# A change to a kernel

A Trainium2 kernel in raw Bass. Each change is traced through the code before it is run; then its result is given, and at the end why.

## The inputs

From the reference program:

~~~python
kernel_name = 'mk_decoder_preln_d1_seqx_r4_4fdc66'
~~~

The reference program's inputs, by name, type and shape:

~~~text
x: float32 [16, 256, 256]
ctx_1024: float32 [16, 77, 256]
L0_attn_W: float32 [256, 768]
L0_xattn_Wq: float32 [256, 256]
L0_xattn_bq: float32 [256]
L0_xattn_Wk: float32 [256, 256]
L0_xattn_bk: float32 [256]
L0_xattn_Wv: float32 [256, 256]
L0_xattn_bv: float32 [256]
L0_ffn_Wfc_s: float32 [256, 1024]
L0_ffn_bfc_s: float32 [1024]
L0_ffn_Wproj_s: float32 [1024, 256]
L0_ffn_bproj_s: float32 [256]
L0_ffn_Wr: float32 [256, 8]
L0_ffn_Wfc: float32 [8, 256, 1024]
L0_ffn_bfc: float32 [8, 1024]
L0_ffn_Wproj: float32 [8, 1024, 256]
L0_ffn_bproj: float32 [8, 256]
~~~

## The kernel

This version passes the check below. Parts that the changes do not touch are left out, as marked.

~~~python
from contextlib import ExitStack
import concourse.bass as bass
from concourse import mybir
F32 = mybir.dt.float32
F16 = mybir.dt.float16
I32 = mybir.dt.int32
U32 = mybir.dt.uint32
ALU = mybir.AluOpType
ACT = mybir.ActivationFunctionType
AX = mybir.AxisListType
ds = bass.ds
P = 128
LN_EPS = 1e-5
ATTN_EPS = 1e-6
W_SCALE = 256.0
A_SCALE = 16.0
UNSCALE = 1.0 / (W_SCALE * A_SCALE)
LAG = 4
SLOTS = 4
def decoder_layer(nc, x, ctx_in, attn_w, wq_in, bq_in, wk_in, bk_in, wv_in, bv_in,
                  fc_s, bfc_s, proj_s, bproj_s, wr_in, fc, bfc, proj, bproj, out):
    B, S, D = x.shape
    CK = ctx_in.shape[1]
    E, _, H = fc.shape
    T = B * S
    TB = S // P
    TILES = T // P
    DK = D // P
    FC = H // P
    BLK = S
    NSH = T // BLK
    FULL = (2 * T - E * (BLK - 1) + BLK - 1) // BLK
    HALF = 2 * T // P + E - 1 - FULL * TB
    NRT = FULL + HALF
    NBLK = NSH + NRT
    ROW_TILES = FULL * TB + HALF
    ROW = D + E + 1
    HALVES = 2 * (E + 1)
    SCALE = float(D) ** -0.5 / (A_SCALE * A_SCALE)
    assert 2 * E == NSH
    PADS = 3
    SEND_FROM, SEND_BLOCKS = 5, 10
    PAD_STEPS = (ROW_TILES + PADS * TB - 1) // (PADS * TB)
    assert FULL == 25 and HALF == 21 and PAD_STEPS < B
    assert S == 256 and D == 256 and H == 1024 and CK <= P
    rows_dram = nc.dram_tensor("rows_by_expert", [PAD_STEPS * PADS * TB * P, ROW], F32).ap()
    rows16_dram = rows_dram.bitcast(F16)[:, 0:2 * D]
    x2_dram = nc.dram_tensor("x2_residual", [T, D], F32).ap()
    def tiles_in(n):
        return TB if n < FULL else 1
    def rows_of(n):
        first = n * BLK if n < FULL else FULL * BLK + (n - FULL) * P
        return slice(first, first + tiles_in(n) * P)
    def sent(n):
        return sum(tiles_in(m) for m in range(n)) * 16
    def tiles_of(ap, b):
        return ap.rearrange("(b t p) n -> b p t n", t=TB, p=P)[ds(b, 1)].rearrange("b p t n -> p (b t) n")
    out_rows = out.rearrange("b s d -> (b s) d")
    x_rows = x.rearrange("b s d -> (b s) d")
    with ExitStack() as stack:
        def sb(name, shape, dt):
            return stack.enter_context(nc.sbuf_tensor(name, shape, dt))
        def pb(name, shape, dt=F32):
            return stack.enter_context(nc.psum_tensor(name, shape, dt))
        def sem(name):
            return stack.enter_context(nc.semaphore(name))
# ... lines 67 to 69 left out
        rows16 = rows[:, :, :].bitcast(F16)
        rows_i = rows[:, :, :].bitcast(I32)
        stage1 = sb("stage_w1", [P, 1024], F32)
        stage2 = sb("stage_w2", [P, 4, 256], F32)
# ... lines 74 to 96 left out
        top_f = sb("top_experts", [P, TILES, 2], F32)
        dest = sb("dest_rows", [P, 2, TILES], I32)
        blk_expert = sb("block_expert", [P, NRT], I32)
        MW = ROW - D
        FW = MW * TB + 512 + 1024 + 512 + 1024 + 1024 + 256
        fbuf = sb("expert_buffers", [P, FW], F32)
        at = [0]
        def cut(n):
            at[0] += n
            return fbuf[:, at[0] - n:at[0]]
# ... lines 107 to 112 left out
        b2blk = cut(256)
        meta = cut(MW * TB).rearrange("p (t w) -> p t w", t=TB)
        gate = [sb(f"gate{i}", [P, TB], F32) for i in range(2)]
        token = [sb(f"token{i}", [P, TB], I32) for i in range(SLOTS)]
        def words(w, first, halves):
            return w[:, first * 2048:(first + halves) * 2048].bitcast(F32)
# ... lines 119 to 121 left out
        def lend(n, pattern=None, **dims):
            for r in regions:
                if r[2] - r[1] >= n:
                    r[1] += n
                    ap = r[0][:, r[1] - n:r[1]]
                    return ap.rearrange(pattern, **dims) if pattern else ap
            raise ValueError("no room")
        proj16 = lend(DK * 3 * D).bitcast(F16).rearrange("p (k l n) -> p k l n", k=DK, l=2)
# ... lines 130 to 164 left out
        def scratch(n):
            route[0][1] += n
            assert route[0][1] <= route[0][2]
            return scratch_words[:, route[0][1] - n:route[0][1]]
        TE = TILES * E
        def te(ap):
            return ap.rearrange("p (t e) -> p t e", e=E)
# ... lines 172 to 174 left out
        iota_te = te(scratch(TE))
        iota_i = scratch(TE).bitcast(I32)
        dlog = scratch(TILES)
        edlog = scratch(TILES)
# ... lines 179 to 188 left out
        dest_f = scratch(2 * TILES).rearrange("p (j t) -> p j t", j=2)
        count_i = scratch(E).bitcast(I32)
        nfull_i = scratch(E).bitcast(I32)
        nfull = scratch(E)
        ones_e = scratch(E)
# ... lines 194 to 196 left out
        rest = scratch(E)
        rest_i = scratch(E).bitcast(I32)
        nhalf_i = scratch(E).bitcast(I32)
        nhalf = scratch(E)
        half_end = scratch(E)
# ... lines 202 to 205 left out
        iota_blk = scratch(FULL)
        iota_blk_i = scratch(FULL).bitcast(I32)
        blk_f = scratch(NRT)
        bank0 = pb("bank0", [P, 512])
# ... lines 210 to 214 left out
        qps = bank3[:, :].rearrange("p (k n) -> p k n", k=DK)
        ctxT_ps = bank7[:, 0:DK * CK].rearrange("p (k n) -> p k n", k=DK)
        k2T_ps = bank7[:, 256:256 + DK * CK].rearrange("p (k n) -> p k n", k=DK)
        row_ps = bank7[:, 256 + DK * CK:256 + DK * CK + CK]
        v2_ps = bank7[:, 0:D]
        sc_ps = bank7[:, 0:TB * CK].rearrange("p (t n) -> p t n", t=TB)
        pT_ps = bank7[:, 0:S]
        pv_ps = bank0[:, :].rearrange("p (t n) -> p t n", t=TB)
        lg_ps = bank6[:, 0:TB * E].rearrange("p (t n) -> p t n", t=TB)
        wT_ps = [bank7[:, :].rearrange("p (k n) -> p k n", k=DK), bank6[:, :].rearrange("p (k n) -> p k n", k=DK)]
        fold_ps = bank7[:, :].rearrange("p (k n) -> p k n", k=DK)
        cols_ps = bank6[:, 0:2 * DK + 1]
        biasT_ps = bank0[:, 0:NB1 + 2 * DK]
        count_ps = bank6[:, :].rearrange("p (j n) -> p j n", j=2)
        hid = [bank_st[:, 0, :], bank_st[:, 1, :], bank3[:, :], bank7[:, :]]
        ysum = [bank_kv[:, c, :].rearrange("p (t n) -> p t n", t=TB) for c in range(2)]
        s = {}
        for name in ("proj_loaded0 proj_loaded1 proj_hi proj_lo const_loaded x_loaded ctx_loaded w1_loaded w2_loaded "
                     "x2_stored pads_stored ones_set ident_set pow_set biasT_done bias_ready sixteen_set wr_hi wr_ready "
                     "sums_step stats_step var_ready rstd_ready xn1_ready xn2_ready xn3_ready "
                     "hi1_ready hi2_ready hi3_ready lo1_ready lo2_ready lo3_ready turned1 turned2 turned3 "
                     "kv_done q_done expk_ready v_copied expq_ready reluk_ready reluq_ready kfeat_ready qfeat_ready "
                     "state_done state_copied attn_done z_step x1_ready "
                     "wkT_done wqT_done wkT_copied wqT_copied fold_done cols_done fold_ready "
                     "ctxT_done ctxT_copied k2v2_done key_hi key_ready v2_ready "
                     "scores_done smax_step smax_ready p_ready rinv_ready pT_done pT_copied pv_done x2_ready "
                     "logits_done logits_copied max_step top_step top_ready w1_hi w2_hi w1_lo w2_lo "
                     "route_step route_iota exp_gate counts_done picked_ready routed rows_sent "
                     "up_done gelu_done g_hi g_ready down_done y_read y_ready "
                     "meta_taken carried meta_loaded xT_loaded0 xT_loaded1 x2blk_loaded b2_loaded "
                     "y_stored0 y_stored1 y_added y_part").split():
            s[name] = sem(name)
        block = stack.enter_context(nc.Block())
        def live(b):
            return not isinstance(b, int) or 0 <= b < B
        def got(eng, name, b):
            eng.wait_ge(s[name], b + 1)
        def got_if(eng, name, b):
            if isinstance(b, int):
                b = min(b, B - 1)
                if b < 0:
                    return
            eng.wait_ge(s[name], b + 1)
        def apart(eng):
            eng.wait_ge(s["ones_set"], 1)
        def steps(eng, step, first, end):
            for i in range(-2, first):
                step(i)
            with eng.Fori(first, end) as i:
                step(i)
            for i in range(end, B + LAG + 1):
                step(i)
        def half_of(i):
            return 2 * E + i if isinstance(i, int) and i in (0, 1) else None
        def stream(eng, body):
            body(0, 0, False, None)
            for G in range(1, NSH):
                body(G, G % 2, False, "shared")
            body(NSH, 0, True, "shared", slot=0, nth=1)
            for n in range(1, NRT):
                body(NSH + n, n % 2, True, "routed", slot=n % SLOTS, nth=n // 2 + 1)
        def width(G):
            return P * tiles_in(G - NSH)
        FIRST_HALF = NSH + FULL
        LAG_FULL, LAG_HALF = 2, 6
        def is_last(G):
            return isinstance(G, int) and G == NBLK - 1
        def next_kind(G, routed):
            if is_last(G):
                return None
            return "routed" if routed or (isinstance(G, int) and G == NSH - 1) else "shared"
        w1_half = fc.rearrange("e (k p) f -> (e k) p f", p=P)
        w2_half = proj.rearrange("e (h c p) n -> (e h) p c n", p=P, c=4)
        @block.sync
        def _(sp):
            def load(dst, src):
                sp.dma_start(dst, src).then_inc(s["const_loaded"], 16)
# ... lines 292 to 306 left out
            def load_half(half, before):
                shared = isinstance(half, int) and half >= 2 * E
                a = w1_shared[half - 2 * E] if shared else w1_half[ds(half, 1)].rearrange("a p f -> p (a f)")
                c = w2_shared[half - 2 * E] if shared else w2_half[ds(half, 1)].rearrange("a p c n -> p (a c) n")
                sp.wait_ge(s["w1_lo"], before)
                sp.dma_start(stage1[:, :], a).then_inc(s["w1_loaded"], 16)
                sp.wait_ge(s["w2_lo"], before)
                sp.dma_start(stage2[:, :, :], c).then_inc(s["w2_loaded"], 16)
            def turn_norm(n, b):
                got(sp, f"lo{n + 1}_ready", b)
                got_if(sp, "q_done" if n == 0 else "scores_done", b - 1)
                sp.dma_start_transpose(xnT[n].rearrange("p t l k n -> p (t l k) n"),
                                       halves16[n].rearrange("p t l n -> p (t l n)")).then_inc(s[f"turned{n + 1}"], 16)
            def step(i):
                if isinstance(i, int) and i == 0:
                    sp.wait_ge(s["proj_lo"], 1)
                if (half := half_of(i)) is not None:
                    load_half(half, half - 2 * E)
                if live(i - 2):
# ... lines 326 to 336 left out
                b = i + 3
                if (isinstance(b, int) and 1 <= b < B) or not isinstance(b, int):
                    sp.wait_ge(s["x_loaded"], b * 16)
                    sp.dma_start(rows[:, ds(b * TB, TB), 0:D], tiles_of(x_rows, b)).then_inc(s["x_loaded"], 16)
                if not isinstance(i, int) or 1 <= i <= PAD_STEPS:
                    n = i - 1
                    sp.dma_start(rows_dram.rearrange("(n q p) w -> n p q w", p=P, q=PADS * TB)[ds(n, 1)]
# ... lines 344 to 355 left out
                    sp.dma_start(tiles_of(x2_dram, b), rows[:, ds(b * TB, TB), 0:D])\
                        .then_inc(s["x2_stored"], 16)
            sp.wait_ge(s["pow_set"], 4)
            for i in range(-2, B + LAG + 1):
                step(i)
            sp.wait_ge(s["logits_done"], B)
            sp.wait_ge(s["pads_stored"], PAD_STEPS * 16)
            def load_b2(G, e):
                sp.wait_ge(s["y_read"], G)
                src = bproj_s.rearrange("(a n) -> a n", a=1) if isinstance(e, int) else bproj[ds(e, 1)]
                sp.dma_start(b2blk, src.broadcast_to([P, D])).then_inc(s["b2_loaded"], 16)
            def finish_shared(G, parity):
                got(sp, "y_ready", G)
                sp.dma_start(tiles_of(out_rows, G), ybuf[parity]).then_inc(s[f"y_stored{parity}"], 16)
            def shared_block(G, parity):
                if isinstance(G, int) and G == 0:
                    sp.wait_ge(s["x2_stored"], B * 16)
                else:
                    sp.wait_ge(s["y_ready"], G)
                sp.dma_start(x2blk, tiles_of(x2_dram, G)).then_inc(s["x2blk_loaded"], 16)
                load_b2(G, E)
                if not (isinstance(G, int) and G == 0):
                    finish_shared(G - 1, 1 - parity)
            for G in range(NSH - 1):
                load_half(G, G + 2)
                shared_block(G, G % 2)
            load_half(NSH - 1, NSH + 1)
            sp.wait_ge(s["rows_sent"], 2 * TILES * 16)
            def load_rows(n):
                sp.wait_ge(s["meta_taken"], n)
                sp.dma_start(meta[:, 0:tiles_in(n), :],
                             rows_dram[rows_of(n), D:ROW].rearrange("(t p) w -> p t w", p=P)).then_inc(s["meta_loaded"], 16)
            def load_xT(n):
                if n >= 2:
                    sp.wait_ge(s["up_done"], FC * (n + (NSH - 1)))
                dst = xT[n % 2] if n < FULL else xT_half[n % 2]
                sp.dma_start_transpose(dst.rearrange("p l k n -> p (l k) n"),
                                       rows16_dram[rows_of(n), :]).then_inc(s[f"xT_loaded{n % 2}"], 16)
            def expert_of(n):
                return sp.value_load(blk_expert[0:1, ds(n, 1)], min_val=0, max_val=E - 1)
            load_rows(0)
            shared_block(NSH - 1, (NSH - 1) % 2)
            load_xT(0)
            load_rows(1)
            load_xT(1)
            load_b2(NSH, expert_of(0))
            finish_shared(NSH - 1, (NSH - 1) % 2)
            load_rows(2)
            for n in range(NRT - 2):
                load_xT(n + 2)
                load_b2(n + (1 + NSH), expert_of(n + 1))
                if n + 3 < NRT:
                    load_rows(n + 3)
            load_b2(NRT - 1 + NSH, expert_of(NRT - 1))
        @block.gpsimd
        def _(pool):
            pool.memset(minus_half[:, :], -0.5)
            pool.memset(pad_row, 0.0).then_inc(s["pow_set"], 1)
            pool.memset(ident[:, :], 0.0).then_inc(s["pow_set"], 1)
            pool.memset(earlier[:, :], 1.0).then_inc(s["pow_set"], 1)
            pool.wait_ge(s["pow_set"], 2)
            pool.affine_select(out=ident[:, :], in_=ident[:, :], compare_op=ALU.not_equal, fill=1.0,
                               base=0, pattern=[[-1, P]], channel_multiplier=1).then_inc(s["ident_set"], 1)
            pool.memset(pad_row.bitcast(I32)[:, ROW - 1:ROW], T).then_inc(s["pow_set"], 1)
            pool.wait_ge(s["pow_set"], 3)
            pool.affine_select(out=earlier[:, :], in_=earlier[:, :], compare_op=ALU.is_gt, fill=0.0,
                               base=0, pattern=[[1, P]], channel_multiplier=-1).then_inc(s["ident_set"], 1)
            def convert_lo(half, before):
                pool.wait_ge(s["w1_hi"], before + 1)
                pool.tensor_tensor(w1[:, ds(half * 2048 + 1024, 1024)], stage1[:, :], w1[:, ds(half * 2048, 1024)],
                                   ALU.subtract).then_inc(s["w1_lo"], 1)
            def step(i):
                if (half := half_of(i)) is not None:
                    convert_lo(half, half - 2 * E)
                if not isinstance(i, int) or i < B + LAG - 1:
                    pool.wait_ge(s["var_ready"], i + 3)
                    pool.tensor_tensor(rstd[:, :], var_eps[:, :], minus_half[:, :], ALU.pow)\
                        .then_inc(s["rstd_ready"], 1)
# ... lines 434 to 444 left out
            pool.wait_ge(s["route_iota"], 5)
            pool.wait_ge(s["routed"], 1)
            pool.wait_ge(s["pads_stored"], PAD_STEPS * 16)
            for t in range(TILES):
# ... lines 449 to 453 left out
            last_token = pool.to_reg(T - 1)
            def add_block(n, slot):
                pool.wait_ge(s["y_ready"], n + (NSH + 1))
                pool.wait_ge(s["carried"], n)
                if isinstance(n, int) and n == 0:
                    for parity in range(2):
                        pool.wait_ge(s[f"y_stored{parity}"], NSH // 2 * 16)
                else:
                    pool.wait_ge(s["y_added"], sent(n))
                pool.tensor_tensor(carrier[:, :], minus_half[:, 0:1], minus_half[:, 0:1], ALU.add)\
                    .then_inc(s["carried"], 1)
                for t in range(tiles_in(n)):
                    pool.indirect_dma_start(
                        out=out_rows, out_offset=bass.IndirectOffsetOnAxis(ap=token[slot][:, t:t + 1].bitcast(U32), axis=0),
                        in_=ybuf[slot % 2][:, t, :], in_offset=None, bounds_check=last_token, oob_is_err=False,
                        compute_op=ALU.add).then_inc(s["y_added"], 16)
            for n in range(NRT):
                add_block(n, n % SLOTS)
            pool.wait_ge(s["y_added"], sent(NRT))
        @block.scalar
        def _(act):
            def copy(dst, src, name):
                act.activation(dst, src, ACT.Copy).then_inc(s[name], 1)
            def convert_w1(half, before):
                act.wait_ge(s["w1_loaded"], (before + 1) * 16)
                act.activation(w1[:, ds(half * 2048, 1024)], stage1[:, :], ACT.Copy, scale=W_SCALE)
                act.activation(stage1[:, :], stage1[:, :], ACT.Copy, scale=W_SCALE).then_inc(s["w1_hi"], 1)
            def convert_w2(half, before):
                act.wait_ge(s["w2_loaded"], (before + 1) * 16)
                act.activation(w2[:, ds(half * 2048, 1024)], flat_stage[1], ACT.Copy, scale=W_SCALE)\
                    .then_inc(s["w2_hi"], 1)
            def high(n, b):
                got(act, f"xn{n + 1}_ready", b)
                if not (isinstance(b, int) and b == 0):
                    act.wait_ge(s[f"turned{n + 1}"], 16 * b)
                act.activation(halves16[n][:, :, 0, :], xn[n], ACT.Copy, scale=A_SCALE).then_inc(s[f"hi{n + 1}_ready"], 1)
            def step(i):
                if live(i - 1):
# ... lines 492 to 495 left out
                half = half_of(i)
                if half is not None:
                    convert_w1(half, half - 2 * E)
                if live(i - 3):
# ... lines 500 to 506 left out
                if live(i - 4):
                    b = i - 4
                    got(act, "xn3_ready", b)
                    act.wait_ge(s["x2_stored"], (b + 1) * 16)
                    act.activation(rows16[:, ds(b * TB, TB), 0:D], xn[2], ACT.Copy, scale=A_SCALE)\
                        .then_inc(s["hi3_ready"], 1)
                if half is not None:
                    convert_w2(half, half - 2 * E)
                if live(i):
# ... lines 516 to 519 left out
                    act.activation(kfeat, bank_kv[:, :, 0:D], ACT.Relu, scale=UNSCALE).then_inc(s["reluk_ready"], 1)
                    act.activation(vones[:, :, 0:D], bank_kv[:, :, D:2 * D], ACT.Copy, scale=UNSCALE)\
                        .then_inc(s["v_copied"], 1)
                if live(i - 3):
                    got(act, "pT_done", i - 3)
                    got_if(act, "pv_done", i - 4)
                    copy(probT[0:CK, :], pT_ps[0:CK, :], "pT_copied")
                if live(i + 1) and not (isinstance(i, int) and i == -1):
                    high(0, i + 1)
                if live(i):
# ... lines 530 to 537 left out
                if isinstance(i, int) and i == 0:
                    act.wait_ge(s["biasT_done"], 1)
                    copy(bias_cols[:, :], biasT_ps, "bias_ready")
                    act.wait_ge(s["wkT_done"], 1)
                    copy(wkT, wT_ps[0], "wkT_copied")
                    act.wait_ge(s["wqT_done"], 1)
                    copy(wqT, wT_ps[1], "wqT_copied")
                    act.activation(wr16[:, :, 0, :], wr, ACT.Copy, scale=W_SCALE).then_inc(s["wr_hi"], 1)
                if isinstance(i, int) and i == 1:
                    act.wait_ge(s["fold_done"], 1)
                    act.activation(fold, fold_ps, ACT.Copy, scale=A_SCALE)
                    act.wait_ge(s["cols_done"], 1)
                    act.activation(fold_cols, cols_ps, ACT.Copy, scale=A_SCALE).then_inc(s["fold_ready"], 1)
                    act.wait_ge(s["fold_ready"], 1)
                if live(i - 2):
                    got(act, "k2v2_done", i - 2)
                    for m in range(DK):
                        act.activation(key16[:, m, 0, :], k2T_ps[:, m, :], ACT.Identity, bias=key_bias[:, m:m + 1])
                    act.activation(row16[0:1, 0, :], row_ps[0:1, :], ACT.Identity, bias=row_bias[0:1, :])\
                        .then_inc(s["key_hi"], 1)
            high(0, 0)
            for k in range(DK):
                act.wait_ge(s[f"proj_loaded{k}"], 16)
                act.activation(proj16[:, k, 0, :], flat_stage[k][:, 0:3 * D], ACT.Copy, scale=W_SCALE)\
                    .then_inc(s["proj_hi"], 1)
            for i in range(-2, B + LAG + 1):
                step(i)
            act.wait_ge(s["route_step"], 1)
            act.activation(edlog, dlog, ACT.Exp).then_inc(s["exp_gate"], 1)
            def convert_last(half, w, stage, loaded, done):
                act.wait_ge(s[loaded], (HALVES - 2 * E + half + 1) * 16)
                act.activation(w[:, half * 2048:half * 2048 + 1024], stage, ACT.Copy, scale=W_SCALE).then_inc(s[done], 1)
            def body(G, parity, routed, before, at_start=False, slot=0, prior=None, nth=None):
                e = E
                if routed:
                    e = act.value_load(blk_expert[0:1, ds(G - NSH, 1)], min_val=0, max_val=E - 1)
                for f in range(FC):
                    got(act, "up_done", FC * G + f)
                    c = FC * G + f
                    at = slice(0, width(G))
                    spare = g32[f % 2]
                    if G >= FIRST_HALF:
                        pair = (c - FC * FIRST_HALF) // 2
                        spare = g32[pair % 2]
                        at = slice(f % 2 * P, f % 2 * P + P)
                        if f % 2 == 0:
                            act.wait_ge(s["g_ready"], FC * FIRST_HALF + pair - 1 if pair < 2 else c - 2)
                    elif c >= 2:
                        act.wait_ge(s["g_ready"], c - 1)
                    bias = bias_cols[:, ds(e * FC + f, 1)]
                    act.activation(spare[:, at], hid[c % 4][:, 0:width(G)], ACT.Gelu_apprx_tanh, bias=bias,
                                   scale=UNSCALE).then_inc(s["gelu_done"], 1)
                    if isinstance(G, int) and G < NSH:
                        if f == 2:
                            convert_last(G, w1, stage1[:, :], "w1_loaded", "w1_hi")
                        elif f == 4:
                            convert_last(G, w2, flat_stage[1], "w2_loaded", "w2_hi")
            act.wait_ge(s["logits_done"], B)
            stream(act, body)
        @block.vector
        def _(dve):
            route_count = [0]
            def chain(op, name, count, own=False):
                op.then_inc(s[name], 1)
                if own:
                    apart(dve)
                dve.wait_ge(s[name], count)
            def layer_norm(n, b):
                got_if(dve, f"hi{n + 1}_ready", b - 1)
                if n == 1 and isinstance(b, int) and b == 0:
                    dve.wait_ge(s["cols_done"], 1)
                for t in range(TB):
                    r = rows[:, ds(b * TB + t, 1), 0:D].rearrange("p a n -> p (a n)")
                    op = dve.tensor_scalar(xn[n][:, t, :], r, mv[:, n, t, 0:1],
                                           rstd[:, n * TB + t:n * TB + t + 1], ALU.subtract, ALU.mult)
                op.then_inc(s[f"xn{n + 1}_ready"], 1)
            def low(n, b):
                got(dve, f"hi{n + 1}_ready", b)
                dve.scalar_tensor_tensor(halves16[n][:, :, 1, :], xn[n], A_SCALE, halves16[n][:, :, 0, :],
                                         ALU.mult, ALU.subtract).then_inc(s[f"lo{n + 1}_ready"], 1)
            def split_w2(half, before):
                dve.wait_ge(s["w2_hi"], before + 1)
                dve.scalar_tensor_tensor(w2[:, ds(half * 2048 + 1024, 1024)], flat_stage[1], W_SCALE,
                                         w2[:, ds(half * 2048, 1024)], ALU.mult, ALU.subtract).then_inc(s["w2_lo"], 1)
            def step(i):
                if live(i - 5):
                    got(dve, "logits_done", i - 5)
# ... lines 625 to 651 left out
                if live(i - 5):
# ... lines 653 to 662 left out
                    dve.tensor_copy(top_f[:, ds(b * TB, TB), :], max8_at[:, :, 0:2]).then_inc(s["top_ready"], 1)
                if (half := half_of(i)) is not None:
                    split_w2(half, half - 2 * E)
                if live(i):
                    got(dve, "reluk_ready", i)
                    dve.scalar_tensor_tensor(kfeat, expk, 1.0, kfeat, ALU.min, ALU.add).then_inc(s["kfeat_ready"], 1)
                if live(i + 1) and not (isinstance(i, int) and i == -1):
                    low(0, i + 1)
                if live(i - 3):
# ... lines 672 to 695 left out
                if norms:
                    for n, b in norms:
                        apart(dve)
                        if n == 0:
                            dve.wait_ge(s["x_loaded"], (b + 1) * 16)
                        else:
                            got(dve, "x1_ready" if n == 1 else "x2_ready", b)
                        for t in range(TB):
                            r = rows[:, ds(b * TB + t, 1), 0:D].rearrange("p a n -> p (a n)")
# ... lines 705 to 732 left out
            def then(op):
                route_count[0] += 1
                chain(op, "route_step", route_count[0])
            def over_e(ap):
                return ap.rearrange("p (t a) -> p t a", a=1).broadcast_to([P, TILES, E])
            def over_t(ap):
                return ap.rearrange("p (a e) -> p a e", a=1).broadcast_to([P, TILES, E])
# ... lines 740 to 749 left out
            def route(part):
# ... lines 751 to 795 left out
                elif part == 11:
                    then(dve.tensor_reduce(blk_f, past, AX.X, ALU.add))
                    dve.tensor_scalar(blk_expert[:, :], blk_f, float(E - 1), None, ALU.min)
                    then(dve.tensor_scalar(full_rows, full_end, float(BLK), None, ALU.mult))
                elif part == 12:
                    then(dve.tensor_tensor(base, upto, totals, ALU.subtract))
                    then(dve.scalar_tensor_tensor(
                        base, full_first.rearrange("p (e a) -> p e a", a=1).broadcast_to([P, E, TILES]), float(BLK),
                        base, ALU.mult, ALU.add))
                elif part == 13:
                    then(dve.scalar_tensor_tensor(jump, half_first, float(P), full_rows, ALU.mult, ALU.subtract))
                    then(dve.tensor_scalar(jump, jump, float(FULL * BLK), None, ALU.add))
                    then(dve.tensor_tensor(place, te(count_ps[:, 0, :]), base.rearrange("p e t -> p t e"), ALU.add))
                elif part == 14:
                    then(dve.tensor_tensor(beyond, place, over_t(full_rows), ALU.is_ge))
                elif part == 15:
                    then(dve.tensor_tensor(beyond, beyond, over_t(jump), ALU.mult))
                    then(dve.tensor_tensor(place, place, beyond, ALU.add))
                else:
                    j = (part - 16) // 2
                    if part % 2 == 0:
                        then(dve.tensor_tensor(chosen, place, hot[j], ALU.mult))
                    else:
                        then(dve.tensor_reduce(dest_f[:, j, :], chosen, AX.X, ALU.add))
                    if part == 19:
                        dve.tensor_copy(dest[:, :, :], dest_f).then_inc(s["routed"], 1)
            def evacuate(G, parity, shared, prior=None):
                dve.wait_ge(s["down_done"], FC * (G + 1))
                dve.wait_ge(s["b2_loaded"], 16 * (G + 1))
                if not (isinstance(G, int) and G == 0):
                    if isinstance(G, int) and G in (NSH, NSH + 1):
                        dve.wait_ge(s[f"y_stored{parity}"], 16 * (NSH // 2))
                    elif shared:
                        if not (isinstance(G, int) and G < 2):
                            dve.wait_ge(s[f"y_stored{parity}"], 16 * prior)
                    else:
                        dve.wait_ge(s["y_added"], sent(G - (NSH + 1)))
                if G >= FIRST_HALF:
                    y = ybuf[parity][:, 0, :]
                    chain(dve.scalar_tensor_tensor(y, ysum[parity][:, 0, :], UNSCALE, b2blk, ALU.mult, ALU.add),
                          "y_part", G - FIRST_HALF + 1)
                    dve.scalar_tensor_tensor(y, ysum[parity][:, 1, :], UNSCALE, y, ALU.mult, ALU.add)\
                        .then_inc(s["y_read"], 1)
                    dve.wait_ge(s["y_read"], G + 1)
                    dve.tensor_scalar(y, y, gate[parity][:, 0:1], None, ALU.mult).then_inc(s["y_ready"], 1)
                    return
                for t in range(TB):
                    op = dve.scalar_tensor_tensor(ybuf[parity][:, t, :], ysum[parity][:, t, :], UNSCALE, b2blk,
                                                  ALU.mult, ALU.add)
                op.then_inc(s["y_read"], 1)
                dve.wait_ge(s["y_read"], G + 1)
                if shared:
                    dve.wait_ge(s["x2blk_loaded"], 16 * (G + 1))
                    dve.tensor_tensor(ybuf[parity], ybuf[parity], x2blk, ALU.add).then_inc(s["y_ready"], 1)
                else:
                    for t in range(TB):
                        op = dve.tensor_scalar(ybuf[parity][:, t, :], ybuf[parity][:, t, :], gate[parity][:, t:t + 1], None, ALU.mult)
                    op.then_inc(s["y_ready"], 1)
            def split_last(half, w, stage, ready, done, chunk):
                dve.wait_ge(s[ready], HALVES - 2 * E + half + 1)
                cols = slice(chunk * 512, chunk * 512 + 512)
                op = dve.scalar_tensor_tensor(w[:, half * 2048 + 1024:half * 2048 + 2048][:, cols], stage[:, cols], W_SCALE,
                                              w[:, half * 2048:half * 2048 + 1024][:, cols], ALU.mult, ALU.subtract)
                if chunk == 1:
                    op.then_inc(s[done], 1)
            def body(G, parity, routed, before, at_start=False, slot=-1, prior=None, nth=None):
                for f in range(FC):
                    c = FC * G + f
                    if G < FIRST_HALF:
                        got(dve, "gelu_done", c)
                        if c >= 4:
                            dve.wait_ge(s["down_done"], c - 3)
                        g = gs[f % 4]
                        chain(dve.tensor_scalar(g[:, 0, :], g32[f % 2], A_SCALE, None, ALU.mult), "g_hi", c + 1)
                        dve.scalar_tensor_tensor(g[:, 1, :], g32[f % 2], A_SCALE, g[:, 0, :], ALU.mult, ALU.subtract)\
                            .then_inc(s["g_ready"], 1)
                    elif f % 2 == 1:
                        pair = (c - FC * FIRST_HALF) // 2
                        got(dve, "gelu_done", c)
                        dve.wait_ge(s["down_done"], FC * FIRST_HALF + pair - 3 if pair < 4 else c - 7)
                        g = gs[pair % 4]
                        dve.tensor_scalar(g[:, 0, :], g32[pair % 2], A_SCALE, None, ALU.mult).then_inc(s["g_hi"], 2)
                        dve.wait_ge(s["g_hi"], c + 1)
                        dve.scalar_tensor_tensor(g[:, 1, :], g32[pair % 2], A_SCALE, g[:, 0, :], ALU.mult, ALU.subtract)\
                            .then_inc(s["g_ready"], 2)
                    if G < 5 and f < 4:
                        route(4 * G + f)
                    if f == (2 if G < FIRST_HALF else 5) and G > 0:
                        evacuate(G - 1, 1 - parity, shared=before == "shared", prior=(G - 1) // 2 if isinstance(G, int) else prior)
                    if isinstance(G, int) and G < NSH:
                        if f in (4, 5):
                            split_last(G, w1, stage1[:, :], "w1_hi", "w1_lo", f - 4)
                        elif f == 7 or (f == 6 and G < NSH - 1):
                            for chunk in (0, 1) if G == NSH - 1 else (f - 6,):
                                split_last(G, w2, flat_stage[1], "w2_hi", "w2_lo", chunk)
                    if f == (6 if G < FIRST_HALF else 7) and next_kind(G, routed) == "routed":
                        n = G + (1 - NSH)
                        expert = dve.value_load(blk_expert[0:1, ds(n, 1)], min_val=0, max_val=E - 1)
                        dve.wait_ge(s["meta_loaded"], 16 * (n + 1))
                        if not (isinstance(n, int) and n < SLOTS):
                            dve.wait_ge(s["y_added"], sent(n - (SLOTS - 1)))
                        nt = tiles_in(n)
                        dve.tensor_copy(gate[1 - parity][:, 0:nt],
                                        meta[:, 0:nt, ds(expert, 1)].rearrange("p t a -> p (t a)"))
                        dve.tensor_copy(token[(slot + 1) % SLOTS][:, 0:nt], meta[:, 0:nt, E].bitcast(I32))\
                            .then_inc(s["meta_taken"], 1)
            stream(dve, body)
            evacuate(NBLK - 1, (NBLK - 1) % 2, shared=False)
        @block.tensor
        def _(pe):
            def tile(t):
                return slice(t * P, (t + 1) * P)
            PASSES = ((0, 0), (0, 1), (1, 0))
            def transpose_weight(dst, w):
                for k in range(DK):
                    for m in range(DK):
                        op = pe.transpose(dst[:, m, tile(k)], w[:, k, tile(m)], ident[:, :])
                return op
            def fold_weights():
                pe.wait_ge(s["wkT_copied"], 1)
                pe.wait_ge(s["wqT_copied"], 1)
                for m in range(DK):
                    for k in range(DK):
                        op = pe.matmul(fold_ps[:, m, :], wkT[:, k, tile(m)], wqT[:, k, :], start=k == 0, stop=k == DK - 1)
                op.then_inc(s["fold_done"], 1)
                pe.wait_ge(s["bias_ready"], 1)
                for col, w, bias in ((0, wqT, bk), (DK, wkT, bq)):
                    for m in range(DK):
                        for k in range(DK):
                            pe.matmul(cols_ps[:, col + m:col + m + 1], w[:, k, tile(m)], bias[:, k:k + 1],
                                      start=k == 0, stop=k == DK - 1)
                for k in range(DK):
                    op = pe.matmul(cols_ps[0:1, 2 * DK:2 * DK + 1], bq[:, k:k + 1], bk[:, k:k + 1],
                                   start=k == 0, stop=k == DK - 1)
                op.then_inc(s["cols_done"], 1)
# ... lines 931 to 1040 left out
            for i in range(-2, B + LAG + 1):
                step(i)
            def up(G, parity, e, f):
                c = FC * G + f
                if c >= 4:
                    pe.wait_ge(s["gelu_done"], c - 3)
                for k in range(DK):
                    w_hi, w_lo = (w1[:, ds(e * 4096 + (k * 2048 + part * 1024 + f * P), P)] for part in range(2))
                    if isinstance(G, int) and G < NSH:
                        out_f = hid[f % 4][:, 0:BLK].rearrange("p (t n) -> p t n", t=TB)
                        x_hi, x_lo = (store[:, G, :, l, k, :] for l in range(2))
                    else:
                        out_f = hid[f % 4][:, 0:width(G)]
                        x_hi, x_lo = ((xT if G < FIRST_HALF else xT_half)[parity][:, l, k, :] for l in range(2))
                    pe.matmul(out_f, w_hi, x_hi, start=k == 0, stop=False)
                    pe.matmul(out_f, w_hi, x_lo, start=False, stop=False)
                    op = pe.matmul(out_f, w_lo, x_hi, start=False, stop=k == DK - 1)
                op.then_inc(s["up_done"], 1)
            def down(G, parity, e, f):
                c = FC * G + f
                got(pe, "g_ready", c)
                if f == 0 and not (isinstance(G, int) and G < 2):
                    pe.wait_ge(s["y_read"], G - 1)
                g = gs[f % 4]
                if G >= FIRST_HALF:
                    g = gs[(c - FC * FIRST_HALF) // 2 % 4][:, :, f % 2 * P:f % 2 * P + P]
                    y = bank_kv[:, parity, :].rearrange("p (l n) -> p l n", l=2)
                    both = w2[:, ds(e * 4096 + ((f // 4) * 2048), 2048)].rearrange("p (l n) -> p l n", l=2)
                    both = both[:, :, (f % 4) * 256:(f % 4) * 256 + D]
# ... lines 1070 to 1074 left out
                for t in range(TB):
                    y = ysum[parity][:, t, :]
                    pe.matmul(y, g[:, 0, tile(t)], w_hi, start=f == 0 and t == 0, stop=False, skip_group_check=True)
                    pe.matmul(y, g[:, 0, tile(t)], w_lo, start=False, stop=False, skip_group_check=True)
# ... lines 1079 to 1081 left out
            def down_lagging(d):
                G = d // FC
                down(G, G % 2, experts[G], d % FC)
            def body(G, parity, routed, before, at_start=False, slot=0, prior=None, nth=None):
                def expert_of(n):
                    return pe.value_load(blk_expert[0:1, ds(n, 1)], min_val=0, max_val=E - 1)
                if isinstance(G, int) and G == NSH:
                    pe.wait_ge(s["routed"], 1)
                    pe.wait_ge(s["w1_lo"], HALVES)
                e = expert_of(G - NSH) if routed else E
                experts[G] = e
                lag = LAG_FULL if G < FIRST_HALF else LAG_HALF
                for f in range(FC):
                    if f == 0 and routed:
                        pe.wait_ge(s[f"xT_loaded{parity}"], 16 * nth)
                    if f == 2 and isinstance(G, int) and G == NSH:
                        pe.wait_ge(s["w2_lo"], HALVES)
                    up(G, parity, e, f)
                    d = FC * G + f - lag
                    if d >= 0 and not (G == FIRST_HALF and f < LAG_HALF - LAG_FULL):
                        down_lagging(d)
                    if f == 1 and isinstance(G, int) and G == 0:
                        pe.wait_ge(s["logits_copied"], B)
                        pe.wait_ge(s["ident_set"], 2)
                        pe.wait_ge(s["ones_set"], 1)
                        pe.wait_ge(s["picked_ready"], 1)
                        pe.matmul(count_ps[:, 0, :], earlier[:, :], picked, start=True, stop=True)
                        pe.matmul(count_ps[:, 1, :], ones16[:, :], picked, start=True, stop=True)\
                            .then_inc(s["counts_done"], 1)
                if is_last(G):
                    for d in range(FC * NBLK - lag, FC * NBLK):
                        down_lagging(d)
# ... lines 1114 to 1117 left out
_INS = ['x', 'ctx_1024', 'L0_attn_W', 'L0_xattn_Wq', 'L0_xattn_bq', 'L0_xattn_Wk', 'L0_xattn_bk', 'L0_xattn_Wv',
        'L0_xattn_bv', 'L0_ffn_Wfc_s', 'L0_ffn_bfc_s', 'L0_ffn_Wproj_s', 'L0_ffn_bproj_s', 'L0_ffn_Wr',
        'L0_ffn_Wfc', 'L0_ffn_bfc', 'L0_ffn_Wproj', 'L0_ffn_bproj']
def kernel(**inputs):
# ... lines 1122 to 1126 left out
    for name in _INS:
        a = np.ascontiguousarray(inputs[name])
        arrays["in_" + name] = a
        args.append(nc.dram_tensor("in_" + name, a.shape, mybir.dt.from_np(a.dtype), kind="ExternalInput").ap())
    out = nc.dram_tensor("out", inputs["x"].shape, F32, kind="ExternalOutput").ap()
# ... lines 1132 to 1135 left out
~~~

## The check

Each version is built for the chip and then run in the instruction-level simulator with its race detector on. The run must end, and the outputs must be finite and agree with the reference within bounds. A version can fail by a data race, a semaphore race, a deadlock, NaN or inf, wrong values, a read of memory that it has not written, or a refusal by the build. The simulator fills memory that was never written with NaN and refuses most reads of bytes that still belong to an earlier tile.

## Change 1, to the kernel above

~~~diff
--- before.py
+++ after.py
@@ -567,10 +567,9 @@
             def convert_last(half, w, stage, loaded, done):
                 act.wait_ge(s[loaded], (HALVES - 2 * E + half + 1) * 16)
                 act.activation(w[:, half * 2048:half * 2048 + 1024], stage, ACT.Copy, scale=W_SCALE).then_inc(s[done], 1)
+            held = [E]
             def body(G, parity, routed, before, at_start=False, slot=0, prior=None, nth=None):
-                e = E
-                if routed:
-                    e = act.value_load(blk_expert[0:1, ds(G - NSH, 1)], min_val=0, max_val=E - 1)
+                e = held[0]
                 for f in range(FC):
                     got(act, "up_done", FC * G + f)
                     c = FC * G + f
@@ -592,6 +591,20 @@
                             convert_last(G, w1, stage1[:, :], "w1_loaded", "w1_hi")
                         elif f == 4:
                             convert_last(G, w2, flat_stage[1], "w2_loaded", "w2_hi")
+                    if f == 7 and next_kind(G, routed) == "routed":
+                        n = G + (1 - NSH)
+                        if n == 0:
+                            act.wait_ge(s["routed"], 1)
+                        held[0] = act.value_load(blk_expert[0:1, ds(n, 1)], min_val=0, max_val=E - 1)
+                        act.wait_ge(s["meta_loaded"], 16 * (n + 1))
+                        act.wait_ge(s["y_ready"], G)
+                        if n >= SLOTS:
+                            act.wait_ge(s["y_added"], sent(n - (SLOTS - 1)))
+                        nt = tiles_in(n)
+                        act.activation(gate[1 - parity][:, 0:nt], meta[:, 0:nt, ds(held[0], 1)].rearrange("p t a -> p (t a)"),
+                                       ACT.Copy)
+                        act.activation(token[(slot + 1) % SLOTS][:, 0:nt], meta[:, 0:nt, E].bitcast(I32), ACT.Copy)\
+                            .then_inc(s["meta_taken"], 1)
             act.wait_ge(s["logits_done"], B)
             stream(act, body)
         @block.vector
@@ -822,6 +835,8 @@
             def evacuate(G, parity, shared, prior=None):
                 dve.wait_ge(s["down_done"], FC * (G + 1))
                 dve.wait_ge(s["b2_loaded"], 16 * (G + 1))
+                if G >= NSH:
+                    dve.wait_ge(s["meta_taken"], G - NSH + 1)
                 if not (isinstance(G, int) and G == 0):
                     if isinstance(G, int) and G in (NSH, NSH + 1):
                         dve.wait_ge(s[f"y_stored{parity}"], 16 * (NSH // 2))
@@ -888,17 +903,6 @@
                         elif f == 7 or (f == 6 and G < NSH - 1):
                             for chunk in (0, 1) if G == NSH - 1 else (f - 6,):
                                 split_last(G, w2, flat_stage[1], "w2_hi", "w2_lo", chunk)
-                    if f == (6 if G < FIRST_HALF else 7) and next_kind(G, routed) == "routed":
-                        n = G + (1 - NSH)
-                        expert = dve.value_load(blk_expert[0:1, ds(n, 1)], min_val=0, max_val=E - 1)
-                        dve.wait_ge(s["meta_loaded"], 16 * (n + 1))
-                        if not (isinstance(n, int) and n < SLOTS):
-                            dve.wait_ge(s["y_added"], sent(n - (SLOTS - 1)))
-                        nt = tiles_in(n)
-                        dve.tensor_copy(gate[1 - parity][:, 0:nt],
-                                        meta[:, 0:nt, ds(expert, 1)].rearrange("p t a -> p (t a)"))
-                        dve.tensor_copy(token[(slot + 1) % SLOTS][:, 0:nt], meta[:, 0:nt, E].bitcast(I32))\
-                            .then_inc(s["meta_taken"], 1)
             stream(dve, body)
             evacuate(NBLK - 1, (NBLK - 1) % 2, shared=False)
         @block.tensor
~~~

### Trace

1. Hunks in order.
- Hunk 1 (scalar): adds `held = [E]`. `body` now takes `e = held[0]` in place of a load of `blk_expert` at its top.
- Hunk 2 (scalar): at `f == 7` adds waits on `routed`, `meta_loaded`, `y_ready` and `y_added`, a load of `blk_expert`, two `ACT.Copy` writes to `gate[1 - parity]` and `token[(slot + 1) % SLOTS]`, and the `meta_taken` increment.
- Hunk 3 (vector, `evacuate`): adds a wait on `meta_taken` for `G >= NSH`.
- Hunk 4 (vector, `body`): removes the two `tensor_copy` ops with their `meta_loaded` and `y_added` waits, the expert load and the `meta_taken` increment.

2. Sizes. The assertions `FULL == 25 and HALF == 21`, `S == 256` and `2 * E == NSH` fit E = 8, T = 4096: (8192 - 2040 + 255) // 256 = 25, and 64 + 7 - 50 = 21. So NSH = 16, NRT = 46, NBLK = 62, FIRST_HALF = 41. Blocks 0 to 15 are shared; blocks 16 to 61 are routed with n = G - 16.

3. Does hunk 1 give each block its own expert? For G = 0 to 15, `held[0]` is E, the shared index. At G = 15, f = 7, `next_kind` gives "routed" and `held[0]` becomes expert 0's value. Block 16 reads it as `e`. At G = 16 the load uses n = 1, for block 17, and it comes after the last bias use of block 16. At G = 61 `next_kind` gives None. The expert indices are right. The first load is behind `act.wait_ge(s["routed"], 1)`, and `routed` comes after part 11's write of `blk_expert` on the vector engine.

4. Semaphore counts of hunk 2. At G = 15, n = 0: `meta_loaded` 16, `y_ready` 15. At G = 30, n = 15: `meta_loaded` 256, `y_ready` 30, `y_added` sent(12) = 12·2·16 = 384. At G = 60, n = 45: `meta_loaded` 736, `y_ready` 60, `y_added` sent(42) = (25·2 + 17)·16 = 1072. `load_rows(n)` waits for `meta_taken` n, so only one metadata load is in flight and a full multiple of 16 is unambiguous.
Could several adds mix on `y_added`? `add_block(n - 3)` itself waits for `sent(n - 3)`, so no later add can supply the count early.

5. Is the old `gate` still in use when ACT overwrites it? `gate[1 - parity]` was last read by `evacuate(G - 1)`. That call ends with the G-th `y_ready` increment, and ACT waits for G. Closed by `act.wait_ge(s["y_ready"], G)`.

6. Is the new `gate` complete before the vector engine reads it? Block G' = 16 + n is served by the ACT body of G' - 1, which brings `meta_taken` to n + 1. Hunk 3 waits for `G - NSH + 1` = n + 1. The increment is on the second activation; the Trainium skill's PSUM page states that ScalarE's queue is strict FIFO and that engine-attached updates fire on completion, so the gate copy ahead of it is covered. The last call, `evacuate(61)`, waits for 46, and ACT makes 46 increments (G = 15 to 60).

7. Can ACT block in a cycle? At G = 16, f = 7 it has issued all eight GELUs and waits for `y_ready` 16, from `evacuate(15)` at f = 2 of vector block 16. That needs `down_done` 128, which the tensor engine reaches with lag 2 at f = 1 of block 16. `evacuate(15)` is below NSH, so it has no `meta_taken` wait. At G = 30, `evacuate(29)` needs `meta_taken` 14, which ACT set at G = 28.
For half blocks, the vector engine evacuates at f = 5 and the tensor engine, with lag 6, finishes the earlier block at f = 5. Neither needs ACT past the GELUs already issued.
On the sync queue, `load_rows(1)` waits for `meta_taken` 1. That needs `routed` 1, `meta_loaded` 16 from `load_rows(0)` ahead of it and `y_ready` 15. `load_rows(n + 3)` waits for the copy made in block 17 + n, whose x and bias loads are earlier in the queue. No cycle.

8. Are the new operands legal? Both activations read and write SBUF at partition 0, with widths 2 or 1. The token copy goes from I32 to I32 through fp32; values are at most T = 4096, below 2^24, so they are exact. The Trainium skill gives ScalarE fp32 internal compute and does not list an int32 restriction. This leaves only a small doubt about a refusal.

9. Which token slot does each n get? `stream` calls shared blocks without a slot: `body(G, G % 2, False, "shared")`. The vector engine's signature is `def body(G, parity, routed, before, at_start=False, slot=-1, ...)`, while ACT's is `... slot=0, ...`. The moved expression is `token[(slot + 1) % SLOTS]`.
- Former place, G = 15: slot = -1, so n = 0 goes to `token[0]`.
- New place, G = 15: slot = 0, so n = 0 goes to `token[1]`.
- G = 16: `slot=0` is passed, so n = 1 goes to `token[1]`, over n = 0's indices.
- G = 17: slot 1, n = 2 to `token[2]`. G = 19: slot 3, n = 4 to `token[0]`.
From n = 1 on the mapping is n % 4; only n = 0 is misplaced.

10. Who reads `token[0]` first? The pool engine runs `add_block(n, n % SLOTS)`, so n = 0 scatters with `token[0]`. Could n = 4 have filled it by then? ACT's write for n = 4 waits for `y_added` sent(1) = 32, which only the two scatters of `add_block(0)` supply. So on every schedule `token[0]` is read before its first write. The tiles come from `sb(f"token{i}", ...)` and no other printed line writes them.
The two writes of `token[1]` are ordered: the second needs `meta_loaded` 32, which follows `meta_taken` 1. So this is not a data race.

11. What does the scatter do? The bytes of `token[0]` are the NaN fill, read through `.bitcast(U32)` as indices. An ordinary fp32 NaN pattern such as 0x7fc00000, taken as an integer, is far above `last_token` = 4095. With `bounds_check=last_token, oob_is_err=False` those rows are dropped without an error, and the DMA should still add 32 to `y_added`, so the pipeline goes on.
The payload `ybuf[0]` is finite, so no NaN enters `out` by this path. Up to 256 routed contributions, block 0 of the first expert, are missing from the output. Those tokens keep finite values that lack one of their two expert terms.

12. Weighing. The gate handshake, counts and progress close. The certain fault is the default `slot=0` in ACT's `body`: n = 0's indices go to `token[1]`, and the first scatter uses an unwritten `token[0]`. The forecast is finite but wrong output, as the integer indices are discarded by the bounds check. A report of the unwritten read itself is the nearest alternative, if the simulator objects to it at the index load.

Verdict before the run: it gives wrong values (chance of passing: 3 in 100).

### Result

The version read memory that it had not written, or went out of bounds.

~~~text
RuntimeError: Attempt to read data for sbuf tensor token0 (id: 37) accessed memory that's uninitialized
~~~

## Trying a fix

Steps 9 and 10 found this fault: the `token0` of the message is `token[0]`, left unwritten by the default `slot=0` in ACT's `body`; id 37 only labels the tensor. ACT's default must be -1, as in the vector engine's `body`.

~~~diff
--- before.py
+++ after.py
@@ -569,5 +569,5 @@
                 act.activation(w[:, half * 2048:half * 2048 + 1024], stage, ACT.Copy, scale=W_SCALE).then_inc(s[done], 1)
             held = [E]
-            def body(G, parity, routed, before, at_start=False, slot=0, prior=None, nth=None):
+            def body(G, parity, routed, before, at_start=False, slot=-1, prior=None, nth=None):
                 e = held[0]
                 for f in range(FC):
~~~

At G = 15 the token copy now goes to slot 0, so `token[0]` holds n = 0's indices before `add_block(0)` scatters; routed calls pass their slot and keep n % 4. No wait or space total changes. The remaining risk is what the early stop hid: a race in the handshake on `gate`, `meta` or `token`, or the int32 copy through ScalarE. The counts recounted through n = 45 close, so a pass is likely. Chance of passing: 87 in 100.

The patched version passed the check.

The pass confirms the changed default: n = 0's indices now reach `token[0]` before the first scatter. It also clears the risks that the forecast named, the handshake on `gate`, `meta` and `token` and the int32 copy, in the simulator only, since the patched version was not run on a chip. The patch cures the fault, adds no wait and gives up no part of the change. The "must" before the run was too strict: with ACT's default left at 0, `token[n % SLOTS]` in the moved line would name the same slots.

## Why change 1 failed

The rule is the check's own: no read of memory that the program has not written. A default argument belongs to the function that declares it, so a moved expression takes its meaning from the new `body`. Before the change, the vector engine's `slot=-1` made `(slot + 1) % SLOTS` give 0 on the last shared block.

By the code, a chip would be harmed too (not run): expert block 0 would use whatever bytes that slot held, and its own indices are lost.

The trace in hindsight. Steps 9 and 10 reached the cause. Step 11 went wrong: "The bytes of `token[0]` are the NaN fill, read through `.bitcast(U32)` as indices." It assumed that the simulator would hand those bytes on and that `bounds_check=last_token` would discard them. The section on the check lists "a read of memory that it has not written" as a failure of its own. Step 10 had shown this read to be certain, and it comes before any output is compared. Step 12 named the unwritten read but ranked it second, though the scatter has to read its indices before it can drop rows.

Step 6 holds: the first kernel relies on the same order in `convert_w1`, where only the second activation increments `w1_hi` and the pool engine then reads what the first one wrote. The patched version keeps the single `meta_taken` increment and passes. The pass also settles step 8's small doubt about a refusal. The recounted values 384 and 1072, and the slot sequence, stand.

To carry over. When code moves between engine bodies that share a caller, compare the default arguments of the two signatures and run the first trip. Where a scatter's read of never-written index bytes is certain, forecast that read itself ahead of its numerical effect.
